# A change to a kernel

A Trainium2 kernel in raw Bass. Each change is traced through the code before it is run; then its result is given, and at the end why.

## The inputs

From the reference program:

~~~python
kernel_name = 'mk_xattn_ffn_d1_seqx_r4_6b7252'
~~~

The reference program's inputs, by name, type and shape:

~~~text
x: float32 [2, 512, 1024]
ctx_4096: float32 [2, 1024, 1024]
L0_xattn_x1_scale: float32 [1]
L0_xattn_x1_zp: float32 [1]
L0_xattn_x2_scale: float32 [1]
L0_xattn_x2_zp: float32 [1]
L0_ffn_gate_w: float32 [8, 1024]
L0_ffn_base_w: float32 [1024, 1024]
L0_ffn_base_b: float32 [1024]
L0_ffn_lora_A: float32 [8, 16, 1024]
L0_ffn_lora_B: float32 [8, 1024, 16]
~~~

## The kernel

This version passes the check below. Parts that the changes do not touch are left out, as marked.

~~~python
from contextlib import ExitStack
import concourse.bass as bass
from concourse import mybir
F32 = mybir.dt.float32
F32R = mybir.dt.float32r
F16 = mybir.dt.float16
I16 = mybir.dt.int16
U16 = mybir.dt.uint16
U8 = mybir.dt.uint8
U32 = mybir.dt.uint32
ALU = mybir.AluOpType
ACT = mybir.ActivationFunctionType
P = 128
HALF = 512
CENTRE = 128.0
QMAX = 255.0
BYTE_ONE = 1024.0
EPS = 1e-5
SCALING = 2.0
RING = 4
QSLOTS = 3
VEC_SCALED = (2, 5)
def xattn_ffn(nc, x, ctx, scales, w_t, ag_t, b_t, base_b, out):
    NB, S, D = x.shape
    S2 = ctx.shape[1]
    TILES = NB * S // P
    TPB = S // P
    KT = D // P
    CT = S2 // P
    AG = ag_t.shape[1] // KT
    ER = b_t.shape[0]
    E = AG - ER
    R = ER // E
    assert ER == P and D == 2 * HALF and CT == KT and TPB == RING and TILES == 2 * TPB
    x_d = x.rearrange("b (t p) d -> (b t) p d", p=P)
    out_d = out.rearrange("b (t p) d -> (b t) p d", p=P)
    ctx_d = ctx.rearrange("b (k p) d -> (b k) p d", p=P)
    w_d = w_t.rearrange("(k p) o -> k p o", p=P)
    place = [(nc.sbuf_base + 63) // 64 * 64]
    def sb(name, shape, dt, at=None):
        size = mybir.dt.size(dt)
        for n in shape[1:]:
            size *= n
        where = place[0] if at is None else at
        if at is None:
            place[0] += (size + 31) // 32 * 32
        return nc.alloc_sbuf_tensor_at(name, shape, dt, offset=where)
    with ExitStack() as stack:
        def psum(name, shape, dt=F32):
            return stack.enter_context(nc.psum_tensor(name, shape, dt))
        def sem(name):
            return stack.enter_context(nc.semaphore(name))
        x_sb = sb("x_sb", [P, TILES, D], F32)
        ring_at = place[0]
        ring = sb("ring", [P, RING, D], F32)
# ... lines 56 to 73 left out
        qx = sb("qx", [P, 2, D], I16)
        c1 = sb("c1", [P, 4, D], F16)
        c1t = sb("c1t", [P, 4, KT, P], F16)
        junk = sb("junk", [P, D], F16)
        zfix = sb("zfix", [P, D], F32)
        csum = sb("csum", [P, D], F16)
        ident_f = sb("ident_f", [P, P], F32)
# ... lines 81 to 99 left out
        qb = sb("qb", [P, TILES], F32)
        rowsum = sb("rowsum", [P, TILES], F32)
        rowfix = sb("rowfix", [P, TILES], F32)
        low_g = sb("low_g", [P, AG], F32)
        top = sb("top", [P, 8], F32)
# ... lines 105 to 109 left out
        assert place[0] <= nc.sbuf_usable_end
        ps_even = [psum(f"ps_even{h}", [P, HALF]) for h in range(2)]
        ps_odd = [psum(f"ps_odd{h}", [P, HALF]) for h in range(2)]
        ps_att = [psum(f"ps_att{h}", [P, HALF]) for h in range(2)]
        ps_t = psum("ps_t", [P, HALF])
        ps_g = psum("ps_g", [P, HALF])
        ffn_bank = [ps_odd, ps_even]
        LAST = TILES - 1
        last_piece = [(ps_even[0], 0, HALF), (ps_even[1], HALF, HALF // 2), (ps_att[0], HALF + HALF // 2, HALF // 2)]
        def att_bank(t):
            return ps_odd if t == 1 else ps_even if t == 2 else ps_att
        def y_bank(t, g):
            return ps_g if (t, g) == (0, 1) else ps_t
        ps_th = ps_t[:, :].bitcast(F16)
        def first_bank(h):
            return (ps_t, ps_odd[0])[h][:, :].bitcast(F16)
        low_t = ps_g[:, HALF - P:HALF]
        x_in = [sem(f"x_in{t}") for t in range(TILES)]
        spare_in = [sem(f"spare_in{k}") for k in range(TPB)]
# ... lines 129 to 134 left out
        consts = sem("consts")
        row_ready = sem("row_ready")
        q_spread = sem("q_spread")
        q_taken = sem("q_taken")
        q_ready = sem("q_ready")
        ss_ready = sem("ss_ready")
        dve_step = sem("dve_step")
        pool_step = sem("pool_step")
        var_ready = [sem(f"var_ready{i}") for i in range(2)]
        rstd_ready = sem("rstd_ready")
        qa_ready = sem("qa_ready")
        qb_ready = sem("qb_ready")
        qx_ready = [sem(f"qx_ready{t}") for t in range(TILES)]
        bytes_ready = sem("bytes_ready")
        c1_ready = sem("c1_ready")
        c1t_psum = sem("c1t_psum")
        c1t_in = {t: sem(f"c1t_in{t}") for t in range(TPB, TILES)}
        c1t_ready = sem("c1t_ready")
        planes_ready = sem("planes_ready")
        planes_in = {t: sem(f"planes_in{t}") for t in range(TPB, TILES)}
        words_ready = sem("words_ready")
        rowsum_ready = sem("rowsum_ready")
        rowfix_ready = sem("rowfix_ready")
        cact_ready = sem("cact_ready")
        cvec_ready = sem("cvec_ready")
        c2_ready = sem("c2_ready")
        csum_ready = sem("csum_ready")
        colsum_psum = sem("colsum_psum")
        zfix_ready = sem("zfix_ready")
        zfix_added = {t: sem(f"zfix_added{t}") for t in range(2, TILES)}
        x1_first = sem("x1_first")
        att_done = sem("att_done")
        att_taken = sem("att_taken")
        y_ready = sem("y_ready")
        bias_added = [sem(f"bias_added{t}") for t in range(TILES)]
        yt_psum = sem("yt_psum")
        yhi_ready = sem("yhi_ready")
        ylo_ready = sem("ylo_ready")
        ag_hi_ready = sem("ag_hi_ready")
        ag_ready = sem("ag_ready")
        whi_ready = sem("whi_ready")
        wlo_ready = sem("wlo_ready")
        bhi_ready = sem("bhi_ready")
        blo_ready = sem("blo_ready")
        ag_done = sem("ag_done")
        top_ready = sem("top_ready")
        ex_ready = sem("ex_ready")
        loww_ready = sem("loww_ready")
        lowt_psum = sem("lowt_psum")
        lthi_ready = sem("lthi_ready")
        ltlo_ready = sem("ltlo_ready")
        ffn_half = sem("ffn_half")
        ffn_done = sem("ffn_done")
        ffn_third = sem("ffn_third")
        out_ready = sem("out_ready")
        ss, ssd1, ssd2, ssdd = (q_ss[:, i:i + 1] for i in range(4))
        act_scaled = [k for k in range(2 * CT) if k not in VEC_SCALED]
        def context_raw(k):
            return x_sb[:, TPB + k, :] if k < TPB else ring[:, k % RING, :]
        def context_landed(eng, k):
            if k < TPB:
                eng.wait_ge(spare_in[k], 16)
            else:
                eng.wait_ge(ring_in[k % RING], 16 * (k // RING))
        def context_scaled(eng, k):
            if k in VEC_SCALED:
                eng.wait_ge(cvec_ready, VEC_SCALED.index(k) + 1)
            else:
                eng.wait_ge(cact_ready, act_scaled.index(k) + 1)
        def low_bytes(t):
            return c1[:, t, :].bitcast(U8).rearrange("p (d two) -> p d two", two=2)[:, :, 0]
        def rows_of(part, t, k):
            return yt[:, t % 2, part, k, :]
        block = stack.enter_context(nc.Block())
        @block.sync
        def _(sp):
            def load_x(t):
                if t >= TPB:
                    context_scaled(sp, t - TPB)
                if t == TPB:
                    for i in range(2, TPB):
                        sp.wait_ge(zfix_added[i], 16)
                sp.dma_start(x_sb[:, t, :], x_d[t]).then_inc(x_in[t], 16)
            def load_context(k):
                if k < TPB:
                    sp.dma_start(context_raw(k), ctx_d[k]).then_inc(spare_in[k], 16)
                    return
                if k >= 2 * RING:
                    context_scaled(sp, k - RING)
                sp.dma_start(context_raw(k), ctx_d[k]).then_inc(ring_in[k % RING], 16)
            def transpose_c1(t):
                sp.wait_ge(c1_ready, t - TPB + 1)
                sp.wait_ge(att_done, 2 * t - 6)
                sp.dma_start(c1t[:, t % 4], c1[:, t % 4, :], transpose=True).then_inc(c1t_in[t], 16)
            def transpose_y(t):
                sp.wait_ge(planes_ready, t - TPB + 1)
                if t > TPB:
                    sp.wait_ge(words_ready, t - TPB)
                for i in range(2):
                    sp.dma_start(yt_planes[:, i], y_planes[:, i, :], transpose=True).then_inc(planes_in[t], 16)
            def load_ag():
                sp.dma_start(ag_raw[:, :], ag_t).then_inc(ag_in, 16)
            def load_w(k):
                sp.dma_start(w_raw[:, k, :], w_d[k]).then_inc(w_in[k], 16)
            def load_b():
                sp.dma_start(b_raw[:, :], b_t).then_inc(b_in, 16)
            def store_last(p):
                _bank, a, n = last_piece[p]
                sp.wait_ge(out_ready, 2 * LAST + p + 1)
                sp.dma_start(out_d[LAST][:, a:a + n], x_sb[:, LAST, a:a + n]).then_inc(stored, 16)
            def store(t, h):
                cols = slice(h * HALF, (h + 1) * HALF)
                sp.wait_ge(out_ready, 2 * t + h + 1)
                sp.dma_start(out_d[t][:, cols], x_sb[:, t, cols]).then_inc(stored, 16)
            load_x(0)
            load_x(1)
# ... lines 251 to 298 left out
        def _(pool):
            steps = [0]
            def chain(ins):
                steps[0] += 1
                ins.then_inc(pool_step, 1)
                pool.wait_ge(pool_step, steps[0])
# ... lines 305 to 313 left out
            def square_constants():
                pool.wait_ge(q_taken, 1)
                chain(pool.tensor_scalar(q_sq[:, 0:1], q_in[:, 0:1], q_in[:, 0:1], 1.0, ALU.mult, ALU.mult))
                chain(pool.tensor_scalar(q_sq[:, 1:2], q_sq[:, 0:1], EPS, 1.0, ALU.mult, ALU.mult))
            def scale_product():
                pool.wait_ge(q_taken, 1)
                chain(pool.tensor_scalar(ss, q_in[:, 0:1], q_in[:, 2:3], 1.0, ALU.mult, ALU.mult))
            def x_scale(t):
                pool.wait_ge(var_ready[0], t + 1)
                chain(pool.tensor_scalar(r_v[:, 0, t:t + 1], mv[:, 0, t, 1:2], q_sq[:, 0:1], q_sq[:, 1:2],
                                         ALU.mult, ALU.add))
                pool.tensor_tensor(qa[:, t:t + 1], r_v[:, 0, t:t + 1], minus_half[:, :],
                                   ALU.pow).then_inc(qa_ready, 1)
            def rstd_x1(t):
                pool.wait_ge(var_ready[1], t + 1)
                chain(pool.tensor_scalar(r_v[:, 1, t:t + 1], mv[:, 1, t, 1:2], EPS, 1.0, ALU.add, ALU.mult))
                pool.tensor_tensor(rstd[:, 1, t:t + 1], r_v[:, 1, t:t + 1], minus_half[:, :],
                                   ALU.pow).then_inc(rstd_ready, 1)
            def quant_constants():
                pool.wait_ge(q_ready, 1)
                chain(pool.tensor_scalar(ssd1, ss, q_d[:, 1:2], 1.0, ALU.mult, ALU.mult))
                chain(pool.tensor_scalar(ssd2, ss, q_d[:, 3:4], 1.0, ALU.mult, ALU.mult))
                pool.tensor_scalar(ssdd, ssd1, q_d[:, 3:4], float(S2), ALU.mult, ALU.mult).then_inc(ss_ready, 1)
            def add_zfix(t):
                pool.wait_ge(zfix_ready, 2 * (t // TPB) + 2)
                pool.wait_ge(qx_ready[t], 1)
                pool.dma_start(x_sb[:, t, :], zfix[:, :], accum_op=ALU.add).then_inc(zfix_added[t], 16)
            def add_bias(t):
                pool.wait_ge(y_ready, t + 1)
                if t == 0:
                    pool.wait_ge(w_in[KT - 1], 16)
                pool.dma_start(x_sb[:, t, :], base_b.rearrange("(a d) -> a d", a=1).broadcast_to([P, D]),
                               accum_op=ALU.add).then_inc(bias_added[t], 16)
            square_constants()
            x_scale(0)
# ... lines 349 to 353 left out
            rstd_x1(0)
            add_zfix(2)
            add_zfix(3)
            rstd_x1(1)
            add_bias(0)
# ... lines 359 to 363 left out
            rstd_x1(3)
            add_zfix(4)
            add_zfix(5)
            x_scale(6)
            x_scale(7)
            add_bias(3)
            rstd_x1(4)
            rstd_x1(5)
            add_zfix(7)
            add_zfix(6)
            rstd_x1(6)
            add_bias(6)
            rstd_x1(7)
            add_bias(5)
            add_bias(7)
            add_bias(4)
        @block.scalar
        def _(act):
            def scale_context(k):
                act.wait_ge(q_ready, 1)
                context_landed(act, k)
                if k >= QSLOTS:
                    act.wait_ge(c2_ready, k - QSLOTS + 1)
                act.activation(qc[:, k % QSLOTS, :], context_raw(k), ACT.Relu, bias=q_in[:, 3:4],
                               scale=q_rec[:, 2:3]).then_inc(cact_ready, 1)
            def scale_x(t):
                act.wait_ge(qb_ready, t + 1)
                if t < TPB:
                    act.wait_ge(bytes_ready, t + 1)
                    to = low_bytes(t)
                else:
                    if t >= TPB + 2:
                        act.wait_ge(c1_ready, t - TPB - 1)
                    to = qx[:, t % 2, :]
                act.activation(to, x_sb[:, t, :], ACT.Relu, bias=qb[:, t:t + 1],
                               scale=qa[:, t:t + 1]).then_inc(qx_ready[t], 1)
            def take_c1t(t):
                act.wait_ge(c1t_psum, t + 2)
                act.activation(c1t[:, t].rearrange("p k m -> p (k m)"), ps_th, ACT.Copy,
                               bias=-(BYTE_ONE + CENTRE)).then_inc(c1t_ready, 1)
            def zero_point_row(t):
                if t < TPB:
                    act.wait_ge(qx_ready[t], 1 if t else 2)
                else:
                    act.wait_ge(c1_ready, t - TPB + 1)
                act.activation(junk[:, :], c1[:, t % 4, :], ACT.Copy, bias=-(BYTE_ONE + CENTRE) if t < TPB else 0.0,
                               accum_out=rowsum[:, t:t + 1]).then_inc(rowsum_ready, 1)
                if t == 0:
                    act.wait_ge(ss_ready, 1)
                act.wait_ge(rowsum_ready, t + 1)
                act.mul(rowfix[:, t:t + 1], rowsum[:, t:t + 1], ssd2).then_inc(rowfix_ready, 1)
            def zero_point_columns(b):
                act.wait_ge(colsum_psum, b + 1)
                if b == 0:
                    act.wait_ge(ss_ready, 1)
                else:
                    act.wait_ge(x1_first, 2)
                    for t in range(2, TPB):
                        act.wait_ge(zfix_added[t], 16)
                for h in range(2):
                    act.activation(zfix[:, h * HALF:(h + 1) * HALF], ps_even[h][:, :], ACT.Identity, bias=ssdd,
                                   scale=ssd1).then_inc(zfix_ready, 1)
            def split_w_hi(k):
                act.wait_ge(w_in[k], 16)
                act.activation(w_hi[:, k, :], w_raw[:, k, :], ACT.Copy).then_inc(whi_ready, 1)
            def split_b_hi():
                act.wait_ge(b_in, 16)
                act.activation(b_hi[:, :], b_raw[:, :], ACT.Copy).then_inc(bhi_ready, 1)
            def split_ag_hi():
                act.wait_ge(ag_in, 16)
                act.activation(ag[:, :, 0, :], ag_raw[:, :].rearrange("p (k n) -> p k n", k=KT),
                               ACT.Copy).then_inc(ag_hi_ready, 1)
            def halve_y(t):
                act.wait_ge(y_ready, t + 1)
                if t > TPB:
                    act.wait_ge(planes_in[t - 1], 32)
                halves = y[:, :].bitcast(U16).rearrange("p (d two) -> p d two", two=2)
                for i in range(2):
                    ins = act.activation(y_planes[:, i, :], halves[:, :, i], ACT.Copy)
                ins.then_inc(planes_ready, 1)
            def join_y(t):
                act.wait_ge(planes_in[t], 32)
                if t > TPB:
                    act.wait_ge(ylo_ready, 2 * t)
                halves = y_words[:, :].bitcast(U16).rearrange("p (d two) -> p d two", two=2)
                for i in range(2):
                    ins = act.activation(halves[:, :, i], yt_planes[:, i].rearrange("p k m -> p (k m)"), ACT.Copy)
                ins.then_inc(words_ready, 1)
            def split_words_hi(t):
                act.wait_ge(words_ready, t - TPB + 1)
                act.wait_ge(ffn_done, t - 1)
                act.activation(yt[:, t % 2, 0].rearrange("p k m -> p (k m)"), y_words[:, :],
                               ACT.Copy).then_inc(yhi_ready, 2)
            def split_y_hi(t, g):
                act.wait_ge(yt_psum, 2 * t + g + 1)
                if t >= 2:
                    act.wait_ge(ffn_done, t - 1)
                if t == 1:
                    act.wait_ge(ag_ready, 1)
                act.activation(yt[:, t % 2, 0, 4 * g:4 * g + 4, :].rearrange("p k m -> p (k m)"), y_bank(t, g)[:, :],
                               ACT.Copy).then_inc(yhi_ready, 1)
            def exp_gate(t):
                act.wait_ge(top_ready, t + 1)
                act.activation(ex[:, :], top[:, 0:1], ACT.Exp, bias=top[:, 1:2], scale=-1.0).then_inc(ex_ready, 1)
            def split_low_hi(t):
                act.wait_ge(lowt_psum, t + 1)
                if t >= 1:
                    act.wait_ge(ffn_done, t)
                act.activation(lt_hi[:, :], low_t, ACT.Copy).then_inc(lthi_ready, 1)
            act.dma_start(q_one[:, :], scales.rearrange("(a b) -> a b", a=1)).then_inc(q_loaded, 16)
            act.preload_act_table_set("natural_log_exp_and_others")
            act.wait_ge(consts, 1)
            scale_context(0)
            scale_context(1)
            scale_x(1)
            take_c1t(1)
            scale_context(3)
            scale_context(4)
            scale_x(2)
            scale_context(6)
            scale_context(7)
            take_c1t(2)
            zero_point_columns(0)
            scale_x(3)
            split_w_hi(0)
            take_c1t(3)
            split_w_hi(1)
            split_w_hi(2)
            split_y_hi(0, 0)
            split_w_hi(3)
            split_y_hi(0, 1)
            split_ag_hi()
            split_w_hi(4)
            scale_context(8)
            split_w_hi(5)
            split_w_hi(6)
            split_y_hi(1, 0)
            split_w_hi(7)
            split_y_hi(1, 1)
            zero_point_row(0)
            exp_gate(0)
            scale_x(4)
            zero_point_row(1)
            scale_context(9)
            split_b_hi()
            scale_context(10)
            split_low_hi(0)
            scale_context(11)
            exp_gate(1)
            scale_context(12)
            split_y_hi(2, 0)
            scale_context(13)
            scale_context(14)
            split_low_hi(1)
            scale_context(15)
            split_y_hi(2, 1)
            scale_x(5)
# ... lines 521 to 543 left out
            join_y(6)
            split_words_hi(6)
            halve_y(7)
            split_low_hi(5)
            join_y(7)
            exp_gate(6)
            split_words_hi(7)
            split_low_hi(6)
            zero_point_row(6)
            zero_point_row(7)
            exp_gate(7)
            split_low_hi(7)
        @block.vector
        def _(dve):
            steps = [0]
            def chain(ins):
                steps[0] += 1
                ins.then_inc(dve_step, 1)
                dve.wait_ge(dve_step, steps[0])
            def row_of_ones():
                dve.memset(one_row[:, :], 1.0).then_inc(row_ready, 1)
            def take_scales():
                dve.wait_ge(q_spread, 1)
                dve.tensor_copy(q_in[:, :], ps_t[:, 0:4]).then_inc(q_taken, 1)
            def quant_reciprocals():
                dve.wait_ge(q_taken, 1)
                chain(dve.reciprocal(q_rec[:, :], q_in[:, :]))
                dve.tensor_scalar(q_d[:, :], q_in[:, :], -1.0, CENTRE, ALU.mult, ALU.add).then_inc(q_ready, 1)
            def variance(ln, t):
                if ln == 0:
                    dve.wait_ge(x_in[t], 16)
                elif t < 2:
                    dve.wait_ge(x1_first, t + 1)
                else:
                    dve.wait_ge(att_taken, 2 * t + 2)
                dve.bn_stats(stats[:, ln, t, 0, :], x_sb[:, t, 0:HALF]).then_inc(dve_step, 1)
                steps[0] += 1
                chain(dve.bn_stats(stats[:, ln, t, 1, :], x_sb[:, t, HALF:D]))
                dve.bn_aggr(mv[:, ln, t, :], stats[:, ln, t, :, :].rearrange("p a b -> p (a b)")).then_inc(var_ready[ln], 1)
            def x_shift(t):
                dve.wait_ge(qa_ready, t + 1)
                dve.scalar_tensor_tensor(out=qb[:, t:t + 1], in0=mv[:, 0, t, 0:1], scalar=qa[:, t:t + 1],
                                         in1=q_in[:, 1:2], op0=ALU.mult, op1=ALU.subtract,
                                         reverse1=True).then_inc(qb_ready, 1)
            def byte_ones(t):
                dve.memset(c1[:, t, :], BYTE_ONE).then_inc(bytes_ready, 1)
            def quantise_first(h):
                dve.wait_ge(qb_ready, 1)
                dve.wait_ge(bytes_ready, 1)
                cols = slice(h * HALF, (h + 1) * HALF)
                dve.tensor_scalar(low_bytes(0)[:, cols], x_sb[:, 0, cols], qa[:, 0:1], qb[:, 0:1],
                                  ALU.mult, ALU.add).then_inc(qx_ready[0], 1)
            def take_first(h):
                dve.wait_ge(c1t_psum, h + 1)
                dve.tensor_scalar(c1t[:, 0, 4 * h:4 * h + 4].rearrange("p k m -> p (k m)"), first_bank(h)[:, 0:HALF],
                                  -(BYTE_ONE + CENTRE), 1.0, ALU.add, ALU.mult).then_inc(c1t_ready, 1)
            def cut_x(t):
                dve.wait_ge(qx_ready[t], 1)
                dve.wait_ge(c1t_psum, t - 2)
                dve.wait_ge(rowsum_ready, t - 3)
                dve.tensor_scalar(c1[:, t % 4, :], qx[:, t % 2, :], QMAX, -CENTRE,
                                  ALU.min, ALU.add).then_inc(c1_ready, 1)
            def scale_context(k):
                dve.wait_ge(q_ready, 1)
                context_landed(dve, k)
                if k >= QSLOTS:
                    dve.wait_ge(c2_ready, k - QSLOTS + 1)
                dve.tensor_scalar(qc[:, k % QSLOTS, :], context_raw(k), q_rec[:, 2:3], q_in[:, 3:4],
                                   ALU.mult, ALU.add).then_inc(cvec_ready, 1)
            def cut_context(k):
                context_scaled(dve, k)
                if k >= CT:
                    dve.wait_ge(att_done, 2 * TPB)
                    dve.wait_ge(colsum_psum, 1)
                dve.tensor_scalar(c2[:, k % CT, :], qc[:, k % QSLOTS, :], QMAX, -CENTRE,
                                  ALU.min, ALU.add).then_inc(c2_ready, 1)
            def add_attention(t):
                if t == 0:
                    dve.wait_ge(ss_ready, 1)
                elif t > 1:
                    dve.wait_ge(zfix_added[t], 16)
                for h in range(2):
                    dve.wait_ge(att_done, 2 * t + h + 1)
                    cols = slice(h * HALF, (h + 1) * HALF)
                    dve.scalar_tensor_tensor(out=x_sb[:, t, cols], in0=att_bank(t)[h][:, :], scalar=ss,
                                             in1=x_sb[:, t, cols], op0=ALU.mult, op1=ALU.add).then_inc(att_taken, 1)
            def add_zfix(t):
                dve.wait_ge(zfix_ready, 2)
                dve.wait_ge(att_taken, 2 * t + 2)
                dve.tensor_tensor(x_sb[:, t, :], x_sb[:, t, :], zfix[:, :], ALU.add).then_inc(x1_first, 1)
            def sum_context(k):
                a = c2[:, 0, :] if k == 1 else csum[:, :]
                if k > 1:
                    dve.wait_ge(csum_ready, k - 1)
                dve.wait_ge(c2_ready, CT + k + 1)
                dve.tensor_tensor(csum[:, :], a, c2[:, k, :], ALU.add).then_inc(csum_ready, 1)
            def normalise_x1(t):
                dve.wait_ge(rstd_ready, t + 1)
                if t > TPB:
                    dve.wait_ge(planes_ready, t - TPB)
                elif t >= 1:
                    dve.wait_ge(yt_psum, 2 * t)
                dve.tensor_scalar(y[:, :], x_sb[:, t, :], mv[:, 1, t, 0:1], rstd[:, 1, t:t + 1],
                                  ALU.subtract, ALU.mult).then_inc(y_ready, 1)
            def split_y_lo(t, g):
                dve.wait_ge(yhi_ready, 2 * t + g + 1)
                ks = slice(4 * g, 4 * g + 4)
                dve.tensor_tensor(yt[:, t % 2, 1, ks, :].rearrange("p k m -> p (k m)"), y_bank(t, g)[:, :],
                                  yt[:, t % 2, 0, ks, :].rearrange("p k m -> p (k m)").bitcast(F32),
                                  ALU.subtract).then_inc(ylo_ready, 1)
            def split_words_lo(t):
                dve.wait_ge(yhi_ready, 2 * t + 2)
                dve.tensor_tensor(yt[:, t % 2, 1].rearrange("p k m -> p (k m)"), y_words[:, :],
                                  yt[:, t % 2, 0].rearrange("p k m -> p (k m)").bitcast(F32),
                                  ALU.subtract).then_inc(ylo_ready, 2)
            def split_w_lo(k):
                dve.wait_ge(whi_ready, k + 1)
                dve.tensor_tensor(w_lo[:, k, :], w_raw[:, k, :], w_hi[:, k, :].bitcast(F32),
                                  ALU.subtract).then_inc(wlo_ready, 1)
            def split_b_lo():
                dve.wait_ge(bhi_ready, 1)
                dve.tensor_tensor(b_lo[:, :], b_raw[:, :], b_hi[:, :].bitcast(F32),
                                  ALU.subtract).then_inc(blo_ready, 1)
            def split_ag_lo():
                dve.wait_ge(ag_hi_ready, 1)
                dve.tensor_tensor(ag[:, :, 1, :], ag_raw[:, :].rearrange("p (k n) -> p k n", k=KT),
                                  ag[:, :, 0, :].bitcast(F32), ALU.subtract).then_inc(ag_ready, 1)
            def top_logits(t):
                dve.wait_ge(ag_done, t + 1)
                if t >= 1:
                    dve.wait_ge(loww_ready, t)
                chain(dve.tensor_copy(low_g[:, :], ps_g[:, 0:AG]))
                chain(dve.tensor_tensor(low_g[:, :], low_g[:, :], ps_g[:, AG:2 * AG], ALU.add))
                dve.max(top[:, :], low_g[:, ER:AG]).then_inc(top_ready, 1)
            def weigh_low(t):
                dve.wait_ge(top_ready, t + 1)
                chain(dve.max_index(top_i[:, :], top[:, :], low_g[:, ER:AG]))
                dve.wait_ge(ex_ready, t + 1)
                chain(dve.tensor_scalar(den[:, :], ex[:, :], 1.0, 1.0 / SCALING, ALU.add, ALU.mult))
                dve.reciprocal(w0[:, :], den[:, :]).then_inc(dve_step, 1)
                steps[0] += 1
                chain(dve.scalar_tensor_tensor(out=hot[:, 0, :], in0=iota[:, :], scalar=top_i[:, 1:2],
                                               in1=ex[:, :].broadcast_to([P, E]), op0=ALU.is_equal, op1=ALU.mult))
                chain(dve.scalar_tensor_tensor(out=hot[:, 1, :], in0=iota[:, :], scalar=top_i[:, 0:1],
                                               in1=hot[:, 0, :], op0=ALU.is_equal, op1=ALU.add))
                if t >= 1:
                    dve.wait_ge(lowt_psum, t)
                dve.scalar_tensor_tensor(out=low_w[:, :].rearrange("p (e r) -> p e r", e=E),
                                         in0=low_g[:, 0:ER].rearrange("p (e r) -> p e r", e=E), scalar=w0[:, :],
                                         in1=hot[:, 1, :].unsqueeze(2).broadcast_to([P, E, R]),
                                         op0=ALU.mult, op1=ALU.mult).then_inc(loww_ready, 1)
            def split_low_lo(t):
                dve.wait_ge(lthi_ready, t + 1)
                dve.tensor_tensor(lt_lo[:, :], low_t, lt_hi[:, :].bitcast(F32), ALU.subtract).then_inc(ltlo_ready, 1)
            def finish_last(p):
                bank, a, n = last_piece[p]
                if p == 0:
                    dve.wait_ge(bias_added[LAST], 16)
                    dve.wait_ge(rowfix_ready, TILES)
                    dve.wait_ge(ffn_half, TILES)
                elif p == 1:
                    dve.wait_ge(ffn_third, 1)
                else:
                    dve.wait_ge(ffn_done, TILES)
                dve.scalar_tensor_tensor(out=x_sb[:, LAST, a:a + n], in0=bank[:, 0:n],
                                         scalar=rowfix[:, LAST:LAST + 1], in1=x_sb[:, LAST, a:a + n],
                                         op0=ALU.add, op1=ALU.add).then_inc(out_ready, 1)
            def finish_tile(t):
                dve.wait_ge(bias_added[t], 16)
                dve.wait_ge(rowfix_ready, t + 1)
                for h in range(2):
                    dve.wait_ge(ffn_done if h else ffn_half, t + 1)
                    cols = slice(h * HALF, (h + 1) * HALF)
                    dve.scalar_tensor_tensor(out=x_sb[:, t, cols], in0=ffn_bank[t % 2][h][:, :],
                                             scalar=rowfix[:, t:t + 1], in1=x_sb[:, t, cols],
                                             op0=ALU.add, op1=ALU.add).then_inc(out_ready, 1)
            row_of_ones()
            for k in range(0, 3):
                byte_ones(k)
            take_scales()
            byte_ones(3)
            quant_reciprocals()
            variance(0, 0)
            variance(0, 1)
            x_shift(0)
            cut_context(0)
            quantise_first(0)
            quantise_first(1)
            x_shift(1)
            cut_context(1)
            take_first(0)
            scale_context(2)
            take_first(1)
            cut_context(2)
            variance(0, 2)
            cut_context(3)
            x_shift(2)
            cut_context(4)
            scale_context(5)
            for k in range(5, 8):
                cut_context(k)
            variance(0, 3)
            add_attention(0)
            x_shift(3)
            add_zfix(0)
            variance(1, 0)
            split_w_lo(0)
            normalise_x1(0)
            add_attention(1)
            split_y_lo(0, 0)
            add_zfix(1)
            split_y_lo(0, 1)
            variance(1, 1)
            split_ag_lo()
            normalise_x1(1)
            split_w_lo(1)
            add_attention(2)
            split_y_lo(1, 0)
            variance(1, 2)
            top_logits(0)
            variance(0, 4)
            split_w_lo(2)
            split_w_lo(3)
            x_shift(4)
            split_y_lo(1, 1)
            weigh_low(0)
            cut_x(4)
            add_attention(3)
            split_w_lo(4)
            split_w_lo(5)
            normalise_x1(2)
            cut_context(8)
            cut_context(9)
            top_logits(1)
            split_w_lo(6)
            split_w_lo(7)
            split_b_lo()
            split_low_lo(0)
            cut_context(10)
            weigh_low(1)
            cut_context(11)
            cut_context(12)
# ... lines 786 to 855 left out
        def _(pe):
            t_bank_free = [None]
            def wait_t_bank():
                if t_bank_free[0] is not None:
                    pe.wait_ge(*t_bank_free[0])
            def spread_scales():
                pe.wait_ge(q_loaded, 16)
                pe.wait_ge(row_ready, 1)
                pe.matmul(ps_t[:, 0:4], one_row[:, :], q_one[:, :], start=True, stop=True).then_inc(q_spread, 1)
            def warm_up(n):
                for _i in range(n):
                    pe.matmul(ps_g[:, :], ones[:, :], ones[:, :].unsqueeze(1).broadcast_to([P, HALF // P, P]),
                              start=True, stop=True)
            def keep_warm():
                pe.wait_ge(var_ready[0], 1)
                for _i in range(3):
                    pe.matmul(ps_g[:, :], ones[:, :], ones[:, :].unsqueeze(1).broadcast_to([P, HALF // P, P]),
                              start=True, stop=True)
            def transpose_first(h):
                pe.wait_ge(qx_ready[0], h + 1)
                for k in range(4):
                    ins = pe.transpose(first_bank(h)[:, k * P:(k + 1) * P], c1[:, 0, (4 * h + k) * P:(4 * h + k + 1) * P],
                                       ident_h[:, :])
                ins.then_inc(c1t_psum, 1)
                if h == 0:
                    t_bank_free[0] = (c1t_ready, 1)
            def transpose_c1(t):
                wait_t_bank()
                pe.wait_ge(qx_ready[t], 1)
                for k in range(KT):
                    ins = pe.transpose(ps_th[:, k * P:(k + 1) * P], c1[:, t % 4, k * P:(k + 1) * P], ident_h[:, :])
                ins.then_inc(c1t_psum, 1)
                t_bank_free[0] = (c1t_ready, t + 2)
            def transpose_y(t, g):
                if y_bank(t, g) is ps_t:
                    wait_t_bank()
                pe.wait_ge(y_ready, t + 1)
                for k in range(4 * g, 4 * g + 4):
                    ins = pe.transpose(y_bank(t, g)[:, (k % 4) * P:(k % 4 + 1) * P], y[:, k * P:(k + 1) * P], ident_f[:, :])
                ins.then_inc(yt_psum, 1)
                if y_bank(t, g) is ps_t:
                    t_bank_free[0] = (ylo_ready, 2 * t + g + 1)
            def attention(t, k, h):
                pe.wait_ge(c2_ready, CT * (t // TPB) + k + 1)
                if t == 0 and k in (0, 4):
                    pe.wait_ge(c1t_ready, k // 4 + 1)
                if k == 0:
                    if 0 < t < TPB:
                        pe.wait_ge(c1t_ready, t + 2)
                    elif t >= TPB:
                        pe.wait_ge(c1t_in[t], 16)
                    if t == 2:
                        pe.wait_ge(zfix_ready, 2)
                    if t == 3:
                        pe.wait_ge(att_taken, 2)
                    if t >= TPB:
                        pe.wait_ge(att_taken, 2 * t)
                ins = pe.matmul(att_bank(t)[h][:, :], c1t[:, t % 4, k, :], c2[:, k, h * HALF:(h + 1) * HALF],
                                start=(k == 0), stop=(k == CT - 1))
                if k == CT - 1:
                    ins.then_inc(att_done, 1)
            def column_sums_first(k):
                pe.wait_ge(c2_ready, k + 1)
                for h in range(2):
                    ins = pe.matmul(ps_even[h][:, :], ones[:, :], c2[:, k, h * HALF:(h + 1) * HALF],
                                    start=(k == 0), stop=(k == CT - 1))
                if k == CT - 1:
                    ins.then_inc(colsum_psum, 1)
            def column_sums_second():
                pe.wait_ge(csum_ready, CT - 1)
                pe.wait_ge(out_ready, 4)
                for h in range(2):
                    ins = pe.matmul(ps_even[h][:, :], ones[:, :], csum[:, h * HALF:(h + 1) * HALF],
                                    start=True, stop=True)
                ins.then_inc(colsum_psum, 1)
            def low_and_gate(t, k):
                if k == 0:
                    if t == 0:
                        pe.wait_ge(ag_ready, 1)
                        pe.wait_ge(ylo_ready, 2)
                    elif t == 1:
                        pe.wait_ge(top_ready, 1)
                    else:
                        pe.wait_ge(ltlo_ready, t)
                if k % 4 == 0:
# ... lines 941 to 950 left out
            def bank_free(t):
                if t == 0:
                    pe.wait_ge(att_taken, 4)
                elif t == 1:
                    pe.wait_ge(att_taken, 6)
                else:
                    pe.wait_ge(out_ready, 2 * (t - 1))
                    if t == 3:
                        pe.wait_ge(zfix_ready, 4)
            def one_pass(t, k, part, w, start):
                for h in range(2):
                    pe.matmul(ffn_bank[t % 2][h][:, :], rows_of(part, t, k), w[:, k, h * HALF:(h + 1) * HALF],
                              start=start, stop=False)
            def base_high(t, k):
                if k == 0:
                    bank_free(t)
                if k % 4 == 0:
                    pe.wait_ge(ylo_ready, 2 * t + k // 4 + 1)
                pe.wait_ge(whi_ready, k + 1)
                one_pass(t, k, 0, w_hi, k == 0)
                one_pass(t, k, 1, w_hi, False)
            def base_low(t, k):
                pe.wait_ge(wlo_ready, k + 1)
                one_pass(t, k, 0, w_lo, False)
            def base(t, k):
                if k == 0:
                    bank_free(t)
                if k % 4 == 0:
                    pe.wait_ge(ylo_ready, 2 * t + k // 4 + 1)
                one_pass(t, k, 0, w_hi, k == 0)
                one_pass(t, k, 0, w_lo, False)
                one_pass(t, k, 1, w_hi, False)
            def base_last(p, k):
                bank, a, n = last_piece[p]
                if k == 0:
                    pe.wait_ge(out_ready, 2 * (LAST - 1))
                    if p == 2:
                        pe.wait_ge(att_taken, 2 * TILES)
                if k % 4 == 0:
                    pe.wait_ge(ylo_ready, 2 * LAST + k // 4 + 1)
                pe.matmul(bank[:, 0:n], rows_of(0, LAST, k), w_hi[:, k, a:a + n], start=(k == 0), stop=False)
                pe.matmul(bank[:, 0:n], rows_of(0, LAST, k), w_lo[:, k, a:a + n], start=False, stop=False)
                pe.matmul(bank[:, 0:n], rows_of(1, LAST, k), w_hi[:, k, a:a + n], start=False, stop=False)
            def lora_last(p):
                bank, a, n = last_piece[p]
                pe.wait_ge(ltlo_ready, TILES)
                pe.matmul(bank[:, 0:n], lt_hi[:, :], b_hi[:, a:a + n], start=False, stop=False)
                pe.matmul(bank[:, 0:n], lt_hi[:, :], b_lo[:, a:a + n], start=False, stop=False)
                ins = pe.matmul(bank[:, 0:n], lt_lo[:, :], b_hi[:, a:a + n], start=False, stop=True)
                ins.then_inc((ffn_half, ffn_third, ffn_done)[p], 1)
            def transpose_low(t):
                pe.wait_ge(loww_ready, t + 1)
                if t == 0:
                    pe.wait_ge(top_ready, 2)
                else:
                    pe.wait_ge(ltlo_ready, t)
                pe.transpose(low_t, low_w[:, :], ident_f[:, :]).then_inc(lowt_psum, 1)
            def lora(t, h):
                if h == 0:
                    pe.wait_ge(ltlo_ready, t + 1)
                    if t == 0:
                        pe.wait_ge(blo_ready, 1)
                cols = slice(h * HALF, (h + 1) * HALF)
                bank = ffn_bank[t % 2][h][:, :]
                pe.matmul(bank, lt_hi[:, :], b_hi[:, cols], start=False, stop=False)
                pe.matmul(bank, lt_hi[:, :], b_lo[:, cols], start=False, stop=False)
                ins = pe.matmul(bank, lt_lo[:, :], b_hi[:, cols], start=False, stop=True)
                ins.then_inc(ffn_done if h else ffn_half, 1)
            pe.wait_ge(consts, 4)
# ... lines 1020 to 1330 left out
_SCALES = ("L0_xattn_x1_scale", "L0_xattn_x1_zp", "L0_xattn_x2_scale", "L0_xattn_x2_zp")
def kernel(**inputs):
    import numpy as _np
    import concourse.bacc as _bacc
    from concourse import mybir as _mybir
    from concourse.bass_utils import run_bass_kernel_spmd as _run
    x = _np.ascontiguousarray(inputs["x"])
    d = x.shape[-1]
# ... lines 1339 to 1350 left out
    aps = {name: nc.dram_tensor(name, a.shape, _mybir.dt.from_np(a.dtype), kind="ExternalInput").ap()
           for name, a in laid.items()}
    out = nc.dram_tensor("out_x", x.shape, _mybir.dt.float32, kind="ExternalOutput").ap()
    xattn_ffn(nc, aps["in_x"], aps["in_ctx"], aps["in_scales"], aps["in_w_t"], aps["in_ag_t"],
              aps["in_b_t"], aps["in_base_b"], out)
    r = _run(nc, [laid], core_ids=[0])
    return r.results[0]["out_x"]
~~~

## The check

Each version is built for the chip and then run in the instruction-level simulator with its race detector on. The run must end, and the outputs must be finite and agree with the reference within bounds. A version can fail by a data race, a semaphore race, a deadlock, NaN or inf, wrong values, a read of memory that it has not written, or a refusal by the build. The simulator fills memory that was never written with NaN and refuses most reads of bytes that still belong to an earlier tile.

## Change 1, to the kernel above

~~~diff
--- before.py
+++ after.py
@@ -1,3 +1,4 @@
+import struct
 from contextlib import ExitStack
 import concourse.bass as bass
 from concourse import mybir
@@ -15,6 +16,7 @@
 CENTRE = 128.0
 QMAX = 255.0
 BYTE_ONE = 1024.0
+TWO_ONES = struct.unpack("<f", struct.pack("<HH", 0x6400, 0x6400))[0]
 EPS = 1e-5
 SCALING = 2.0
 RING = 4
@@ -163,6 +165,7 @@
         zfix_ready = sem("zfix_ready")
         zfix_added = {t: sem(f"zfix_added{t}") for t in range(2, TILES)}
         x1_first = sem("x1_first")
+        columns_taken = sem("columns_taken")
         att_done = sem("att_done")
         att_taken = sem("att_taken")
         y_ready = sem("y_ready")
@@ -397,10 +400,6 @@
                     to = qx[:, t % 2, :]
                 act.activation(to, x_sb[:, t, :], ACT.Relu, bias=qb[:, t:t + 1],
                                scale=qa[:, t:t + 1]).then_inc(qx_ready[t], 1)
-            def take_c1t(t):
-                act.wait_ge(c1t_psum, t + 2)
-                act.activation(c1t[:, t].rearrange("p k m -> p (k m)"), ps_th, ACT.Copy,
-                               bias=-(BYTE_ONE + CENTRE)).then_inc(c1t_ready, 1)
             def zero_point_row(t):
                 if t < TPB:
                     act.wait_ge(qx_ready[t], 1 if t else 2)
@@ -411,16 +410,22 @@
                 if t == 0:
                     act.wait_ge(ss_ready, 1)
                 act.wait_ge(rowsum_ready, t + 1)
+                if t == 0:
+                    act.activation(rowfix[:, t:t + 1], rowsum[:, t:t + 1], ACT.Identity, bias=ssdd,
+                                   scale=ssd2).then_inc(rowfix_ready, 1)
+                    return
                 act.mul(rowfix[:, t:t + 1], rowsum[:, t:t + 1], ssd2).then_inc(rowfix_ready, 1)
             def zero_point_columns(b):
                 act.wait_ge(colsum_psum, b + 1)
                 if b == 0:
                     act.wait_ge(ss_ready, 1)
                 else:
-                    act.wait_ge(x1_first, 2)
+                    act.wait_ge(x1_first, 1)
                     for t in range(2, TPB):
                         act.wait_ge(zfix_added[t], 16)
                 for h in range(2):
+                    if b == 0:
+                        act.wait_ge(columns_taken, h + 1)
                     act.activation(zfix[:, h * HALF:(h + 1) * HALF], ps_even[h][:, :], ACT.Identity, bias=ssdd,
                                    scale=ssd1).then_inc(zfix_ready, 1)
             def split_w_hi(k):
@@ -476,17 +481,14 @@
             scale_context(0)
             scale_context(1)
             scale_x(1)
-            take_c1t(1)
             scale_context(3)
             scale_context(4)
             scale_x(2)
             scale_context(6)
             scale_context(7)
-            take_c1t(2)
             zero_point_columns(0)
             scale_x(3)
             split_w_hi(0)
-            take_c1t(3)
             split_w_hi(1)
             split_w_hi(2)
             split_y_hi(0, 0)
@@ -572,8 +574,11 @@
             def variance(ln, t):
                 if ln == 0:
                     dve.wait_ge(x_in[t], 16)
-                elif t < 2:
-                    dve.wait_ge(x1_first, t + 1)
+                elif t == 0:
+                    dve.wait_ge(att_taken, 2)
+                    dve.wait_ge(columns_taken, 2)
+                elif t == 1:
+                    dve.wait_ge(x1_first, 1)
                 else:
                     dve.wait_ge(att_taken, 2 * t + 2)
                 dve.bn_stats(stats[:, ln, t, 0, :], x_sb[:, t, 0:HALF]).then_inc(dve_step, 1)
@@ -586,7 +591,7 @@
                                          in1=q_in[:, 1:2], op0=ALU.mult, op1=ALU.subtract,
                                          reverse1=True).then_inc(qb_ready, 1)
             def byte_ones(t):
-                dve.memset(c1[:, t, :], BYTE_ONE).then_inc(bytes_ready, 1)
+                dve.memset(c1[:, t, :].bitcast(F32), TWO_ONES).then_inc(bytes_ready, 1)
             def quantise_first(h):
                 dve.wait_ge(qb_ready, 1)
                 dve.wait_ge(bytes_ready, 1)
@@ -596,6 +601,10 @@
             def take_first(h):
                 dve.wait_ge(c1t_psum, h + 1)
                 dve.tensor_scalar(c1t[:, 0, 4 * h:4 * h + 4].rearrange("p k m -> p (k m)"), first_bank(h)[:, 0:HALF],
+                                  -(BYTE_ONE + CENTRE), 1.0, ALU.add, ALU.mult).then_inc(c1t_ready, 1)
+            def take_c1t(t):
+                dve.wait_ge(c1t_psum, t + 2)
+                dve.tensor_scalar(c1t[:, t].rearrange("p k m -> p (k m)"), ps_th,
                                   -(BYTE_ONE + CENTRE), 1.0, ALU.add, ALU.mult).then_inc(c1t_ready, 1)
             def cut_x(t):
                 dve.wait_ge(qx_ready[t], 1)
@@ -619,7 +628,7 @@
                                   ALU.min, ALU.add).then_inc(c2_ready, 1)
             def add_attention(t):
                 if t == 0:
-                    dve.wait_ge(ss_ready, 1)
+                    dve.wait_ge(columns_taken, 2)
                 elif t > 1:
                     dve.wait_ge(zfix_added[t], 16)
                 for h in range(2):
@@ -627,10 +636,18 @@
                     cols = slice(h * HALF, (h + 1) * HALF)
                     dve.scalar_tensor_tensor(out=x_sb[:, t, cols], in0=att_bank(t)[h][:, :], scalar=ss,
                                              in1=x_sb[:, t, cols], op0=ALU.mult, op1=ALU.add).then_inc(att_taken, 1)
-            def add_zfix(t):
+            def add_columns():
+                dve.wait_ge(colsum_psum, 1)
+                dve.wait_ge(ss_ready, 1)
+                dve.wait_ge(qx_ready[0], 2)
+                for h in range(2):
+                    cols = slice(h * HALF, (h + 1) * HALF)
+                    dve.scalar_tensor_tensor(out=x_sb[:, 0, cols], in0=ps_even[h][:, :], scalar=ssd1,
+                                             in1=x_sb[:, 0, cols], op0=ALU.mult, op1=ALU.add).then_inc(columns_taken, 1)
+            def add_zfix():
                 dve.wait_ge(zfix_ready, 2)
-                dve.wait_ge(att_taken, 2 * t + 2)
-                dve.tensor_tensor(x_sb[:, t, :], x_sb[:, t, :], zfix[:, :], ALU.add).then_inc(x1_first, 1)
+                dve.wait_ge(att_taken, 4)
+                dve.tensor_tensor(x_sb[:, 1, :], x_sb[:, 1, :], zfix[:, :], ALU.add).then_inc(x1_first, 1)
             def sum_context(k):
                 a = c2[:, 0, :] if k == 1 else csum[:, :]
                 if k > 1:
@@ -736,6 +753,7 @@
             take_first(1)
             cut_context(2)
             variance(0, 2)
+            take_c1t(1)
             cut_context(3)
             x_shift(2)
             cut_context(4)
@@ -743,15 +761,17 @@
             for k in range(5, 8):
                 cut_context(k)
             variance(0, 3)
+            add_columns()
+            take_c1t(2)
             add_attention(0)
             x_shift(3)
-            add_zfix(0)
             variance(1, 0)
             split_w_lo(0)
             normalise_x1(0)
+            take_c1t(3)
             add_attention(1)
             split_y_lo(0, 0)
-            add_zfix(1)
+            add_zfix()
             split_y_lo(0, 1)
             variance(1, 1)
             split_ag_lo()
~~~

### Trace

1. Hunks in order.
- `import struct`, `TWO_ONES`: an fp32 constant with bits 0x64006400.
- New semaphore `columns_taken`.
- ACT `take_c1t` removed (read `ps_th`, wrote `c1t[:, t]`, incremented `c1t_ready`).
- `zero_point_row(0)`: `rowfix[:,0] = rowsum*ssd2 + ssdd`.
- `zero_point_columns`: b=1 waits `x1_first>=1`; b=0 waits `columns_taken>=h+1` before reading `ps_even[h]`.
- ACT order: three `take_c1t` calls go.
- `variance(1,t)`: t=0 waits `att_taken>=2`, `columns_taken>=2`; t=1 waits `x1_first>=1`.
- `byte_ones`: memset through an F32 view of `c1[:, t, :]`.
- DVE `take_c1t`: `ps_th` to `c1t[:, t]`, increments `c1t_ready`.
- `add_attention(0)` waits `columns_taken>=2` instead of `ss_ready`.
- New `add_columns`: `x_sb[:,0] += ps_even[h]*ssd1`; `add_zfix` serves tile 1 only.
- DVE order: `take_c1t(1..3)` and `add_columns()` inserted, `add_zfix(0)` dropped.

2. `byte_ones`. 0x6400 is fp16 with exponent field 25, 2^10 = 1024. The fp32 pattern 0x64006400 is a normal number and survives pack and unpack exactly. A row of 1024 fp16 is 512 fp32 words; row t starts at t*2048 bytes from an `sb` address that is a multiple of 32. Both halves of each word become 1024.0, the bytes written before.

3. DVE `take_c1t`. One PSUM input read as F16, an SBUF output, two immediates. `ps_th` is [128,1024] F16 and `c1t[:, t]` flattens to KT*P = 1024. The Trainium skill, page "PSUM — Partial Sum Buffer", allows VectorE reads of any dtype at element alignment and one PSUM tensor input. The result is x − 1152, times 1.0. `c1t_psum` takes 1, 2 from `transpose_first`, then 3, 4, 5 for t = 1, 2, 3, matching `t + 2`. `c1t_ready` now comes from DVE alone: 1, 2, then 3, 4, 5, matching `t_bank_free[0] = (c1t_ready, t + 2)` and the attention waits.

4. Waits lost with ACT's `take_c1t`. They told ACT that PE had finished transposes of `c1`. Later ACT instructions write `c1[:, t]` for other t (`scale_x(2)`, `scale_x(3)`), `zfix`, `w_hi`, `qc`, each under its own printed waits. The first ACT read of `ps_t` afterwards is `split_y_hi(0, 0)` under `yt_psum>=1`, and `transpose_y` calls `wait_t_bank()` first. `cut_x(t)` keeps `dve.wait_ge(c1t_psum, t - 2)`. No printed access depended on them.

5. Values. Before: tile 0 received `zfix = colsum*ssd1 + ssdd` ahead of the second layer norm. Now it receives `colsum*ssd1` in `add_columns`, and `ssdd` enters through `rowfix[:,0]`, added in `finish_tile(0)`. `ssdd` is a [P,1] column, constant along a row, so the mean subtraction in `normalise_x1` cancels it and the variance is unchanged; the residual output gets it once. `bias=ssdd, scale=ssd2` are written by Pool before `ss_ready`: `ssd2` by a chained instruction, `ssdd` by the one that increments; the t == 0 wait covers both. Only rounding differs.

6. `add_columns` accesses. It writes `x_sb[:,0]`; earlier readers are `variance(0,0)` and `quantise_first`, closed by `dve.wait_ge(qx_ready[0], 2)`, which follows `qb_ready` and `var_ready`. Does ACT read `ps_even[h]` at the same time as DVE? The PSUM page counts read against read as a collision. ACT waits `columns_taken>=1` before bank 0 and `>=2` before bank 1, so ACT on bank 0 overlaps only DVE on bank 1. The next PE write to `ps_even` is `attention(2)` under `zfix_ready>=2`, which follows both ACT reads and so both DVE reads. `ssd1` and `ss` are covered by `ss_ready>=1`, kept in `add_columns` ahead of `add_attention(0)`. The same-engine read-after-write on `x_sb[:,0]` is closed by `columns_taken>=2`, and `variance(1,0)` by `att_taken>=2`.

7. `x1_first` now reaches 1 only. Both printed waits ask 1. The sync lines show `zfix_added`, not `x1_first`. DVE reads `zfix` only in `add_zfix()`, so `x1_first>=1` still guards the b=1 overwrite.

8. Can the new DVE order deadlock? PE's order (lines 1020 to 1330) is left out; the passing orders bound it.
- `take_c1t(1)` needs `transpose_c1(1)`, now before `cut_context(3)`. In the passing ACT order `take_c1t(1)` preceded `scale_context(3)`, so that transpose never needed `c2_ready>=4`. Its own needs are `c1t_ready>=1` and `qx_ready[1]`, which follows `x_shift(1)`. What PE places before it could need at most `c2_ready>=3`, already issued on DVE.
- `add_columns` needs `colsum_psum>=1`, which PE gives after `column_sums_first(7)`. Could PE first wait on `c1t_ready>=4`, from `take_c1t(2)`, now queued behind `add_columns`? Waiters on 4 are `attention(2)` at k=0 and a `wait_t_bank()` after `transpose_c1(2)`. `attention(2)` also waits `zfix_ready>=2`, so it follows the column sums. `transpose_c1(3)` waits `qx_ready[3]`, from `scale_x(3)`, which ACT issues after `zero_point_columns(0)`. `transpose_y(0,0)` waits `y_ready>=1`, which in the passing code followed `add_zfix(0)` and `zfix_ready>=2`. All three lie after the column sums on PE.
- ACT's `zero_point_columns(0)` blocks on `columns_taken`; DVE before `add_columns` needs from ACT contexts up to 7 and, through `take_c1t(1)`, `scale_x(1)`, which ACT issues earlier. `ss_ready` comes from Pool lines that are left out; ACT already needed it at this point.
- `take_c1t(2)` needs `c1t_ready>=3` and `qx_ready[2]`; it preceded `zero_point_columns(0)` before, so PE reaches it without `zfix_ready`.

9. `take_c1t(3)` sits after `normalise_x1(0)` and before `add_attention(1)`, `split_y_lo(0, 0)`. It needs `transpose_c1(3)`. In the passing ACT order `take_c1t(3)` preceded `split_y_hi(0, 0)`. Had PE put `transpose_y(0,0)` first, `transpose_c1(3)` would wait `ylo_ready>=1`, behind `yhi_ready`, behind ACT's blocked `take_c1t(3)`: a cycle in code that passes. So the transpose comes first. Could PE wait on a DVE signal issued after this point, such as `att_taken>=4` in `bank_free(0)`? `base_high(0,0)` also needs `ylo_ready>=1`, hence comes after `transpose_y(0,0)`. `attention(2)` needs `c1t_ready>=4` and `zfix_ready>=2`, both earlier; `low_and_gate(0)` needs `ylo_ready>=2`, later. In the other direction, `normalise_x1(0)` needs `rstd_x1(0)` on Pool and `att_done>=2`, neither behind `c1t_ready>=5`, since `attention(3)` itself waits `att_taken>=2`. `scale_x(3)` needs `x_shift(3)`, issued before. PE's `transpose_y(0,0)` then finds `c1t_ready` at 5 and `y_ready` at 1.

10. Did `normalise_x1(0)` carry `zfix_ready>=2` to others? The old chain made `y_ready>=1` imply it. Printed readers of `zfix` wait on `zfix_ready` themselves (Pool `add_zfix`, DVE `add_zfix`), and the next `ps_even` writers are `attention(2)` and, later, the base passes behind `bank_free(1)` under `att_taken>=6`.

11. Weighing. No step reached a fault. The riskiest new access is the pair of engines reading `ps_even[h]`, closed by `act.wait_ge(columns_taken, h + 1)`; next is the placing of `add_columns` before `take_c1t(2)`, closed in step 8 by the waits of the PE functions. The residual doubt lies in PE and Pool orders that are left out. The version is expected to pass.

Verdict before the run: it passes the check (chance of passing: 84 in 100).

### Result

The version passed the check.

## Why change 1 passed

A near version failed with a data race:

~~~text
PsumBankConflict: PSUM bank conflict (core 0): DVE READ(ps_even0) and the earlier Activation READ(ps_even0) both use PSUM bank 0, partitions 0-31, and nothing orders them: the earlier instruction is Activation instruction #10 and engine DVE is only synchronized with Activation instructions through #9.
Prior Instruction I-382 : ACT Activation wait:S[ss_ready]>=1 out=[dt.float32@zfix_70_set:[[1024, 128], [1, 512]]] in=[dt.float32@ps_even0_set:[[512, 128], [1, 512]], dt.float32@q_ss_84_set+3:[[4, 128], [1, 1]], dt.float32@q_ss_84_set+1:[[4, 128], [1, 1]], 0] func=ActivationFunctionType.Identity  update:S[zfix_ready]++1
[cut]
~~~

From that version to this one:

~~~diff
--- before.py
+++ after.py
@@ -425,4 +425,6 @@
                         act.wait_ge(zfix_added[t], 16)
                 for h in range(2):
+                    if b == 0:
+                        act.wait_ge(columns_taken, h + 1)
                     act.activation(zfix[:, h * HALF:(h + 1) * HALF], ps_even[h][:, :], ACT.Identity, bias=ssdd,
                                    scale=ssd1).then_inc(zfix_ready, 1)
@@ -925,5 +927,4 @@
                     if t == 2:
                         pe.wait_ge(zfix_ready, 2)
-                        pe.wait_ge(columns_taken, 2)
                     if t == 3:
                         pe.wait_ge(att_taken, 2)
~~~

The weakest place is the column-sum bank pair. The change gives `ps_even[h]` a second reader: DVE in `add_columns` (`in0=ps_even[h][:, :], scalar=ssd1`) beside ACT in `zero_point_columns(0)`. Both start from `colsum_psum>=1` and `ss_ready>=1`, so those waits do not order them. The deciding rule comes from the Trainium skill, page "PSUM — Partial Sum Buffer": two engines on one bank and quadrant at once collide, a ScalarE read with a VectorE read included. The message agrees.

The line that keeps it right is `act.wait_ge(columns_taken, h + 1)`. DVE increments `columns_taken` once per bank, so ACT reads bank h only after DVE has finished it. ACT on `ps_even[0]` can overlap only DVE on `ps_even[1]`.

The near version lacked that wait. It ordered PE behind both readers instead, with `pe.wait_ge(columns_taken, 2)` in `attention` for `t == 2`. That guarded the later overwrite, not the two reads. The message names ACT's `I-382`, reading `ps_even0` and updating `zfix_ready`, against a DVE read of `ps_even0`, likely the h = 0 instruction of `add_columns`. In the original kernel ACT was the only reader of the column sums. With the ACT wait in place, `zfix_ready>=2` implies `columns_taken>=2`, so the PE wait can go. On a chip: not run.

The trace in hindsight. Step 6 decided it: it asked whether ACT and DVE read `ps_even[h]` together, applied the read-against-read rule, and closed it with `columns_taken>=h+1`, the wait whose absence failed the near version. It also saw that `zfix_ready>=2` covers both DVE reads for `attention(2)`. Steps 8 and 9 rested on left-out PE and Pool orders, bounded by inference from the passing orders; step 7 covered only the printed waits on `x1_first`. The pass settles, for the simulator, that no deadlock arises from the new DVE order, that no unseen wait needs `x1_first` at 2, and that moving `ssdd` into `rowfix` stays within bounds.

To carry over. When a change in raw Bass adds a second engine as reader of a PSUM bank, check that a semaphore orders the two readers against each other per bank; a shared wait on the producer, or a wait by the next writer on both, does not do it.
